# A change to a kernel

A Trainium2 kernel in raw Bass. Each change is traced through the code before it is run; then its result is given, and at the end why.

## The inputs

The reference program's inputs, by name, type and shape:

~~~text
L0_attn_a_x: float32 [2, 1024, 128]
L0_attn_a_time_maa_x: float32 [1, 1, 128]
L0_attn_a_time_maa_w: float32 [1, 1, 128]
L0_attn_a_time_maa_k: float32 [1, 1, 128]
L0_attn_a_time_maa_v: float32 [1, 1, 128]
L0_attn_a_time_maa_r: float32 [1, 1, 128]
L0_attn_a_maa_w1: float32 [128, 128]
L0_attn_a_maa_w2: float32 [4, 32, 128]
L0_attn_a_decay_w1: float32 [128, 64]
L0_attn_a_decay_w2: float32 [64, 128]
L0_attn_a_time_decay: float32 [1, 1, 128]
L0_attn_a_time_faaaa: float32 [1, 16, 1, 1, 8]
L0_attn_a_Wr: float32 [128, 128]
L0_attn_a_Wk: float32 [128, 128]
L0_attn_a_Wv: float32 [128, 128]
L0_attn_a_Wo: float32 [128, 128]
L0_attn_a_ln_g: float32 [128]
L0_attn_a_ln_b: float32 [128]
L0_attn_b_w_qkv: float32 [3072, 128]
L0_attn_b_w_out: float32 [128, 1024]
L0_attn_b_b_out: float32 [128]
L0_ffn_gate_w: float32 [128, 32]
L0_ffn_shared_gate_w: float32 [128, 256]
L0_ffn_shared_up_w: float32 [128, 256]
L0_ffn_shared_down_w: float32 [256, 128]
L0_ffn_routed_gate_w: float32 [32, 128, 256]
L0_ffn_routed_up_w: float32 [32, 128, 256]
L0_ffn_routed_down_w: float32 [32, 256, 128]
~~~

## The kernel

This version passes the check below. Parts that the changes do not touch are left out, as marked.

~~~python
from contextlib import ExitStack
from dataclasses import dataclass
import concourse.bass as bass
from concourse import mybir
F32 = mybir.dt.float32
BF16 = mybir.dt.bfloat16
I32 = mybir.dt.int32
U32 = mybir.dt.uint32
ALU = mybir.AluOpType
ACT = mybir.ActivationFunctionType
AX = mybir.AxisListType.X
P = 128
C = 128
BATCH = 2
SEQ = 1024
TOK = BATCH * SEQ
TILES = TOK // P
CHUNK = 512
CT = CHUNK // P
STEPS = TOK // CHUNK
HALVES = SEQ // CHUNK
# ... lines 22 to 24 left out
HEADS_A = 16
N_A = C // HEADS_A
DECAY = 64
MIX = 32
HEADS_B = 16
D_B = 64
PAIRS = HEADS_B * D_B // P
LEVELS = 5
QK = 3 * CHUNK
TILES_B = QK // P
EXPERTS = 32
INNER = 256
WROW = 2 * INNER + INNER // P * C
SLOT_ROWS = 32
SLOTS = 96
SIDE = P // SLOT_ROWS
# ... lines 41 to 43 left out
HALF_TILES = TILES // 2
TABLE = EXPERTS * HALF_TILES
WARM_FIRST, WARM_BETWEEN = 2, 1
assert SLOTS >= TOK // SLOT_ROWS + EXPERTS - 1 and RUNS % 8 == 0
CONST = {}
# ... lines 49 to 67 left out
def hybrid_block(nc, w, out):
    with ExitStack() as ctx:
        def sb(name, shape, dt=F32):
# ... lines 71 to 73 left out
        psum = ctx.enter_context(nc.psum_tensor("psum", [P, 8 * 512], F32))
        bank = [psum[:, i * 512:i * 512 + 512] for i in range(8)]
# ... lines 76 to 80 left out
        shared_up = sb("shared_up", [P, 2 * INNER])
        shared_down = sb("shared_down", [P, INNER // P * C])
        zeros = sb("zeros", [P, C])
        place_col = sb("place_col", [P, 2])
# ... lines 85 to 90 left out
        stat = sb("stat", [P, 4 * CT])
# ... lines 92 to 98 left out
        def constant(name):
            at, width = CONST[name]
            return const[:, at:at + width]
        ident = constant("ident")
# ... lines 103 to 110 left out
        dve_chain, act_chain, pool_chain = sem("dve_chain"), sem("act_chain"), sem("pool_chain")
# ... lines 112 to 168 left out
        def after(eng, signal, count):
            if count > 0:
                eng.wait_ge(signal, count)
        def turned(columns):
            return columns.rearrange("p (h q j) -> p j q h", q=2, j=4)
        def a_pe(pe):
# ... lines 175 to 263 left out
            def project_y(c):
                pe.wait_ge(s["yn_copied"], c + 1)
                pe.wait_ge(s["diag"], min(c + 2, STEPS))
                after(pe, s["added"], c)
                if c == 0:
                    pe.wait_ge(loaded_turned, TURNED_LOADS * 16)
                for t in range(CT):
                    i = pe.matmul(OB[:, t * C:t * C + C], a_ynt[:, t * P:t * P + P], wo_turned, start=True, stop=True)
                i.then_inc(s["o"], 1)
# ... lines 273 to 303 left out
            def keep_busy_last(n):
                pe.wait_ge(s["kv"], N_A * STEPS)
                for _ in range(n):
                    pe.matmul(WIDE[2][:, :], ident, wrkvo, start=True, stop=True)
            for c in range(STEPS + 1):
                now, next_, later_, back = c < STEPS, c + 1 < STEPS, c + 2 < STEPS, 1 <= c
# ... lines 310 to 322 left out
                    mix_out(c + 1)
                if back:
# ... lines 325 to 336 stand in the diff
                    decay_hidden(c + 1)
                    decay_out(c + 1)
                    project(c + 1, 0)
                else:
                    if now:
# ... lines 342 to 356 left out
                if c == STEPS - 1:
                    pe.wait_ge(s["kv"], N_A * c + HALF + 1)
# ... lines 359 to 364 stand in the diff
                    project_y(c - 1)
        def a_act(act):
            chain = Chain(act, act_chain)
            def norm_x(c):
                act.wait_ge(s["shift"], c + 1)
# ... lines 370 to 491 left out
            for c in range(STEPS + 1):
                now, next_, later_, back = c < STEPS, c + 1 < STEPS, c + 2 < STEPS, 1 <= c
# ... lines 494 to 497 left out
                if c == STEPS:
                    front_copy(act, 0, 1)
# ... lines 500 to 507 stand in the diff
                    decay_log(c + 1)
                if c == STEPS - 1:
# ... lines 510 to 512 left out
                if c == STEPS - 1:
                    front_norm(act, 0, 0)
                if next_:
# ... lines 516 to 531 stand in the diff
                if later_:
                    mix(c + 2)
                if c == 1:
# ... lines 535 to 540 stand in the diff
                pool.tensor_tensor(a_rstd[which][c], a_stats[which][c][:, 1:2 * CT:2], constant("half")[:, 0:CT], ALU.pow)\
                    .then_inc(s[("rstd", "rstd_y")[which]], 1)
# ... lines 543 to 548 left out
            def mixed(c, f):
                pool.wait_ge(s["shifted"], 2 * c + f - 1)
                pool.wait_ge(s["xx"], c + 1)
                pool.tensor_tensor(a_t[f], a_t[f], a_xx, ALU.mult).then_inc(s["tv"], 1)
            def products(c):
                pool.wait_ge(s["rkv"], 3 * c + 3)
                after(pool, s["diag_in"], c)
                pool.tensor_tensor(a_ruk, a_r[c % 2], a_k[c % 2], ALU.mult).then_inc(s["ruk"], 1)
            def weigh(c, m):
                pool.wait_ge(s["state"], N_A * c + m + 1)
                after(pool, s["picked"], 2 * c + (m >= HALF))
                pool.tensor_tensor(a_g[m % HALF], a_r[c % 2], a_state[:, m, 0:CHUNK], ALU.mult).then_inc(s["g"], 1)
            def diagonal(c):
                pool.wait_ge(s["diag"], c + 1)
                pool.tensor_tensor(a_diag, a_diag, a_v[c % 2], ALU.mult).then_inc(s["dv"], 1)
# ... lines 564 to 576 left out
            pool.tensor_copy(later_bf, constant("later")).then_inc(zero_row, 1)
            pool.memset(mask_bf, -1e30).then_inc(masks, 1)
# ... lines 579 to 586 stand in the diff
                    weigh(c, 1)
                if c == STEPS - 1:
                    front_power(pool, 0, 0)
# ... lines 590 to 608 left out
        def a_dve(dve):
# ... lines 610 to 622 left out
            def shift(which, c, seen):
                dve.wait_ge(s[("rstd", "rstd_y")[which]], seen)
                dve.scalar_tensor_tensor(a_shift[which][c], a_stats[which][c][:, 0:2 * CT:2], -1.0, a_rstd[which][c],
                                         ALU.mult, ALU.mult).then_inc(s[("shift", "shift_y")[which]], 1)
# ... lines 627 to 687 left out
            for c in range(STEPS):
# ... lines 689 to 717 left out
                if back:
                    shift(1, c - 1, c)
                if c == STEPS - 1:
                    front_shift(dve, 0, 1)
                for m in range(HALF, N_A):
# ... lines 723 to 738 stand in the diff
        used[0] = 0
        f_gated = [carve(CHUNK) for _ in range(2)]
        f_h = [carve(CHUNK) for _ in range(2)]
# ... lines 742 to 762 left out
        f_picks = [carve(TABLE) for _ in range(2)] + [carve(HALF_TILES)]
# ... lines 764 to 779 left out
        EARLY, EARLY_TILES, EARLY_AT = 2, 2 * CT, used[0] - WROW
        used[0] = EARLY_AT
        f_early_xs = carve(EARLY_TILES * ROW).rearrange("p (i c) -> p i c", c=ROW)
        f_early_xt, f_early_half = carve(EARLY * CHUNK), first_half()
# ... lines 784 to 801 left out
        PER.update(shift=STEPS - 1, xn=STEPS - 1)
        PER.update({n: 2 for n in "ids counts placed".split()})
        PER.update(scored=3)
        PER.update({n: 1 for n in "xn_last slot_col slot_row rows".split()})
        PER.update(shared=4 * STEPS, gated=2 * STEPS, h=2 * STEPS)
        gathered = [sem(f"f_gathered{c}") for c in range(STEPS)]
        scattered, returned = sem("f_scattered"), [sem(f"f_returned{j}") for j in range(4)]
        slot_in, w_slot = [sem(f"f_slot_in{j}") for j in range(8)], [sem(f"f_w_slot{j}") for j in range(6)]
        def front_done(eng, k, name, count):
            if count > 0:
                eng.wait_ge(t[name], PER[name] * k + count)
        def rows_bank(k, c):
            if k == 0:
                return bank[(2, 3, 1, 0)[c]]
            return ring("rows", c, 0) if c < EARLY else bank[c % 2]
# ... lines 817 to 824 stand in the diff
            return col[:, c * width:c * width + width]
        def front_statistics(dve, chain, c, between=lambda: None):
# ... lines 827 to 834 left out
            dve.tensor_scalar(var, var, EPS, None, ALU.add).then_inc(ln_var, 1)
        def front_power(pool, k, c):
            norm_power(pool, c + LN_F[k], f_stats[c][:, 1:2 * CT:2], f_rstd[c])
        def front_shift(dve, k, c):
            dve.wait_ge(ln_rstd, LN_F[k] + c + 1)
            dve.scalar_tensor_tensor(f_shift[c], f_stats[c][:, 0:2 * CT:2], -1.0, f_rstd[c], ALU.mult, ALU.mult)\
               .then_inc(t["shift"], 1)
        def front_norm(act, k, c):
            front_done(act, k, "shift", c + 1)
            for i in range(CT):
                ins = act.activation(rows_of(k, c)[:, i], x_tok[:, c * CHUNK + i * C:c * CHUNK + i * C + C],
                                     ACT.Identity, scale=f_rstd[c][:, i:i + 1], bias=f_shift[c][:, i:i + 1])
            ins.then_inc(t["xn"], 1)
        def front_turn(pe, k, c):
            if c == STEPS - 1:
                front_done(pe, k, "xn_last", 1)
            else:
                front_done(pe, k, "xn", c + 1)
            for i in range(CT):
                mm = pe.transpose(rows_bank(k, c)[:, i * P:i * P + P], rows_of(k, c)[:, i], ident)
            mm.then_inc(t["xt"], 1)
        def front_copy(act, k, c):
            front_done(act, k, "xt", c + 1)
            act.activation(turned_rows(k, c), rows_bank(k, c)[:, :], ACT.Copy).then_inc(t["xt_copied"], 1)
        def front_logits(pe, k, c):
            front_done(pe, k, "xt_copied", c + 1)
            for i in range(CT):
# ... lines 862 to 886 stand in the diff
        def front_score(act, k, part):
            front_done(act, k, "best", 2 * part + 2)
            cols = slice(part * HALF_TILES, part * HALF_TILES + HALF_TILES)
            if part == 0:
                act.activation(f_score[:, cols], f_best[:, cols], ACT.Exp, scale=-1.0).then_inc(t["scored"], 1)
            else:
                act.activation(f_score[:, cols], f_best[:, cols], ACT.Sigmoid).then_inc(t["scored"], 1)
        def front_inverse(dve, chain, k):
            front_done(dve, k, "scored", 1)
            score = f_score[:, 0:HALF_TILES]
            chain(dve.tensor_scalar(score, score, 1.0, None, ALU.add))
            dve.reciprocal(score, score).then_inc(t["scored"], 1)
        def front_scale(pool, k, c):
            front_done(pool, k, "xt", c + 1)
            front_done(pool, k, "scored", 2 if c < EARLY else 3)
            rows = rows_of(k, c)
# ... lines 903 to 925 left out
        def row_numbers(dve, chain, a, part):
            cols = slice(part * HALF_TILES, part * HALF_TILES + HALF_TILES)
            chain(dve.tensor_tensor(a.place, a.place, one_hot_of(part), ALU.mult))
            chain(dve.reduce_sum(f_place_row[:, cols], a.place.rearrange("p (e i) -> p i e", e=EXPERTS), AX))
            dve.tensor_copy(f_row[:, cols], f_place_row[:, cols]).then_inc(t["placed"], 1)
        def first_slots(dve, chain, k):
            a = half_of(k, 0)
            if k == 0:
                front_done(dve, k, "counts", 1)
            else:
                dve.wait_ge(h["logits_in"], EARLY + 1)
            chain(dve.tensor_tensor_scan(a.upto, tile_reset, a.counts, 0.0, ALU.mult, ALU.add))
            whole_slots(dve, chain, a)
            chain(dve.tensor_tensor_scan(a.taken, a.slots, zeros[:, 0:EXPERTS], 0.0, ALU.add, ALU.add))
            chain(dve.tensor_tensor(a.over, by(a.upto)[:, :, HALF_TILES - 1], a.slots, ALU.subtract))
            chain(dve.tensor_tensor(a.first, a.taken, a.slots, ALU.subtract))
        def first_rows(dve, chain, k):
            a = half_of(k, 0)
# ... lines 944 to 953 stand in the diff
            start = by(a.counts)[:, :, 0]
            chain(dve.tensor_tensor(start, start, before.over, ALU.add))
            chain(dve.tensor_tensor_scan(a.upto, tile_reset, a.counts, 0.0, ALU.mult, ALU.add))
            whole_slots(dve, chain, a)
            chain(dve.tensor_tensor_scan(a.taken, a.slots, zeros[:, 0:EXPERTS], before.taken[:, EXPERTS - 1:EXPERTS],
                                         ALU.add, ALU.add))
            chain(dve.tensor_tensor(a.first, a.taken, a.slots, ALU.subtract))
            chain(dve.tensor_tensor(a.jump, a.first, before.taken, ALU.subtract))
            chain(dve.tensor_tensor(a.place, a.upto, a.rank, ALU.add))
            chain(dve.scalar_tensor_tensor(by(a.upto), by(a.place), 0.0, spread(a.jump), ALU.is_ge, ALU.mult))
# ... lines 964 to 973 stand in the diff
                pe.matmul(bank[2 + n][:, :], shared_up[:, n * P:n * P + P], turned_rows(k, c),
                          start=True, stop=True).then_inc(t["shared"], 1)
        def shared_out(pe, k, c):
            front_done(pe, k, "h", 2 * c + 2)
            front_done(pe, k, "down", c)
            front_done(pe, k, "placed", 1)
            for i in range(CT):
                for half in range(2):
                    mm = pe.matmul(bank[6][:, i * C:i * C + C], f_h[half][:, i * P:i * P + P],
                                   shared_down[:, half * C:half * C + C], start=(half == 0), stop=(half == 1))
            mm.then_inc(t["y_shared"], 1)
        def gate_shared(act, k, c, n):
            front_done(act, k, "shared", 4 * c + 2 * n + 1)
            front_done(act, k, "h", 2 * (c - 1) + n + 1)
            act.activation(f_gated[n], bank[2 + n][:, :], ACT.Silu).then_inc(t["gated"], 1)
        def product_shared(dve, k, c):
            front_done(dve, k, "y_shared", c)
            for n in range(2):
                front_done(dve, k, "shared", 4 * c + 2 * n + 2)
                front_done(dve, k, "gated", 2 * c + n + 1)
                dve.tensor_tensor(f_h[n], f_gated[n], bank[4 + n][:, :], ALU.mult).then_inc(t["h"], 1)
        def add_shared(dve, k, c):
            chunk = x_tok[:, c * CHUNK:c * CHUNK + CHUNK]
            front_done(dve, k, "y_shared", c + 1)
            dve.tensor_tensor(chunk, chunk, bank[6][:, :], ALU.add).then_inc(t["down"], 1)
        def f_pe(pe, k):
            def done(eng, name, count):
                if count > 0:
# ... lines 1002 to 1020 stand in the diff
            pe.matmul(bank[7][0:1, 0:P], f_slot_col, ident, start=True, stop=True).then_inc(t["slot_row"], 1)
            shared_out(pe, k, late)
            for c in range(late + 1, STEPS):
                shared_in(pe, k, c)
# ... lines 1025 to 1035 left out
            def turn_in(s):
                pe.wait_ge(slot_in[s % 8], 16 * (RUNS // 8 * k + s // 8 + 1))
                pe.transpose(bank[s % 2][:, 0:P], f_gx[s % 8][:, 0:C], ident).then_inc(t["gx_t"], 1)
# ... lines 1039 to 1053 left out
            def down(s):
                done(pe, "sht", s + 1)
                done(pe, "y_copied", s - 1)
                for half in range(2):
                    for j, weights in enumerate(side_weights(s, 2 * INNER + half * C, C)):
                        rows = slice(half * P + SLOT_ROWS * j, half * P + SLOT_ROWS * j + SLOT_ROWS)
                        mm = pe.matmul(bank[6 + s % 2][SLOT_ROWS * j:SLOT_ROWS * j + SLOT_ROWS, 0:C], f_sht[s % 2][:, rows],
                                       weights, start=(half == 0), stop=(half == 1))
                mm.then_inc(t["y"], 1)
# ... lines 1063 to 1073 left out
        def f_act(act, k):
            def done(eng, name, count):
# ... lines 1076 to 1091 stand in the diff
                for n in range(2):
                    gate_shared(act, k, c, n)
            def copy_in(s):
                done(act, "gx_t", s + 1)
                done(act, "gu", s - 1)
                act.activation(f_gxt[s % 2], bank[s % 2][:, 0:P], ACT.Copy).then_inc(t["gxt"], 1)
            def gate(s):
                done(act, "gu", s + 1)
                done(act, "sh", s - 1)
                act.activation(f_sg[s % 2], bank[2 + s % 2][:, 0:INNER], ACT.Silu).then_inc(t["sg"], 1)
            def copy_y(s):
                done(act, "y", s + 1)
                after(act, returned[s % 4], 16 * (RUNS // 4 * k + s // 4))
                act.activation(f_gy[s % 4], bank[6 + s % 2][:, 0:C], ACT.Copy).then_inc(t["y_copied"], 1)
            def copy_weights(s):
                done(act, "y", s - 4)
                at = act.value_load(f_slot_at[0:1, SIDE * s + 1:SIDE * s + 2], min_val=0, max_val=(EXPERTS - 1) * WROW)
                act.activation(f_w_act[s % 5], experts[:, bass.ds(at, WROW)], ACT.Copy).then_inc(t["w_act"], 1)
# ... lines 1110 to 1122 left out
        def f_dve(dve, chain, k):
            def done(eng, name, count):
                if count > 0:
# ... lines 1126 to 1134 stand in the diff
                ins = dve.tensor_scalar(rows_of(k, c)[:, i], x_tok[:, c * CHUNK + i * C:c * CHUNK + i * C + C],
# ... lines 1136 to 1144 stand in the diff
            product_shared(dve, k, late)
            done(dve, "slot_row", 1)
            chain(dve.tensor_scalar(f_slot_row[0:1, :], bank[7][0:1, 0:SLOTS], float(WROW), None, ALU.mult))
            dve.tensor_copy(f_slot_at[0:1, :], f_slot_row[0:1, :]).then_inc(t["rows"], 1)
# ... lines 1149 to 1157 left out
            def copy_h(s):
                done(dve, "sh_t", s + 1)
                done(dve, "y", s - 1)
                dve.tensor_copy(f_sht[s % 2], bank[4 + s % 2][:, 0:INNER]).then_inc(t["sht"], 1)
            def copy_weights(s):
                done(dve, "y", s - 4)
                at = dve.value_load(f_slot_at[0:1, SIDE * s + 2:SIDE * s + 3], min_val=0, max_val=(EXPERTS - 1) * WROW)
                dve.tensor_copy(f_w_dve[s % 5], experts[:, bass.ds(at, WROW)]).then_inc(t["w_dve"], 1)
# ... lines 1166 to 1181 left out
        def scatter(pool, k, tiles):
            last = tiles[-1] // HALF_TILES
            front_done(pool, k, "scaled", 2 * last + 2)
            front_done(pool, k, "ids", last + 1)
            front_done(pool, k, "placed", last + 1)
            pool.wait_ge(zeroed, 64)
            for i in tiles:
                pool.indirect_dma_start(out=sorted_x[k], out_offset=bass.IndirectOffsetOnAxis(ap=f_row[:, i:i + 1], axis=0),
                                        in_=row_of(k, i), in_offset=None).then_inc(scattered, 16)
        def f_pool(pool, k):
            def done(eng, name, count):
                if count > 0:
                    eng.wait_ge(t[name], PER[name] * k + count)
# ... lines 1195 to 1206 stand in the diff
            def address(s):
                pool.wait_ge(slot_in[s % 8], 16 * (RUNS // 8 * k + s // 8 + 1))
# ... lines 1209 to 1218 left out
        def f_sp(sp, k):
# ... lines 1220 to 1222 left out
            def weights(s):
                done(sp, "y", s - 5)
                at = sp.value_load(f_slot_at[0:1, SIDE * s + 3:SIDE * s + 4], min_val=0, max_val=(EXPERTS - 1) * WROW)
                sp.dma_start(f_w[s % 6], w["experts"][:, bass.ds(at, WROW)]).then_inc(w_slot[s % 6], 16)
# ... lines 1227 to 1254 left out
        b_e = [carve(QK) for _ in range(2)]
        b_y, b_zt, b_rec, b_yn = carve(SEQ), carve(SEQ), carve(SEQ), carve(SEQ)
        b_rz = carve(SEQ // 32)
        b_w, b_wo = [carve(3 * P) for _ in range(2)], [carve(C) for _ in range(2)]
        b_bias = carve(C)
        b_ones = carve(D_B)
        b_bn, b_stats = carve(CT * 6), [carve(2 * CT) for _ in range(STEPS)]
# ... lines 1262 to 1268 stand in the diff
        assert used[0] <= BACK_AT, used[0]
        b_warm = carve(1)
# ... lines 1271 to 1273 left out
        for b in range(BATCH):
            at = 0
            for level in range(1, LEVELS + 1):
                width = SEQ // 2 ** level
                b_pool[b].append(coarse_of[b][0] if level == 1 else coarse_of[b][1][:, at:at + width])
                at += 0 if level == 1 else width
        h = {n: sem("b_" + n) for n in (
            "shift xn xt x pooled packed packed_odd ready coarse proj drained scored subbed turned expd weighed merged summed y_out z_out divided normed o biased "
            "acc logits_in").split()}
        w_in, wo_in, bias_in = [sem(f"b_w_in{r}") for r in range(2)], [sem(f"b_wo_in{r}") for r in range(2)], sem("b_bias_in")
# ... lines 1284 to 1292 stand in the diff
                filled += [("in", n + 1, j) for j in range(IN) if j not in IN_Y]
# ... lines 1294 to 1303 stand in the diff
        S, Y, Z = bank[2:4], bank[4:6], bank[6:8]
        def turned_in(c):
            return Z[c] if c < 2 else ring("turn", c, 0)
        scores_of = psum[:, 2 * 512:4 * 512].rearrange("p (h i k) -> p h i k", h=2, k=D_B)
        FINE, ROUGH = slice(0, 8), slice(8, TILES_B)
        def chunk_of(a, part):
            a = a[:, 0:2 * CHUNK] if part == FINE else a[:, 2 * CHUNK:QK]
            return a.rearrange("p (h i k) -> p h i k", h=2, k=D_B)
# ... lines 1312 to 1334 left out
        def places(r, i):
            if i < 8:
                return [(slice(0, 64), lambda a: a[:, 64 * i:64 * i + 64])]
            if i < 11:
                span, first = (2, 4 * (i - 8)) if i < 10 else (4, 0)
                return [(slice(0, 64), lambda a: a.rearrange("p (g c s) -> p g c s", c=32, s=span)
                         [:, first:first + 4, 16:32, span - 1])]
            found = [(slice(0, 32), lambda a: a.rearrange("p (g c s) -> p g c s", c=32, s=8)[:, :, 16:32, 7]),
                     (slice(32, 48), lambda a: a[:, 256 + 15:512:16])]
            if r == 1:
                found.append((slice(48, 64), lambda a: a[:, 31:512:32]))
            return found
# ... lines 1347 to 1357 left out
        def last_place(r, i, cols):
            return i == TILES_B - 1 and cols.stop == (48, 64)[r]
        def b_pe(pe):
# ... lines 1361 to 1405 left out
            def values(n):
                b = n // PAIRS
                for i in range(TILES_B):
# ... lines 1409 to 1414 left out
                    if i % 4 == 3:
                        mm.then_inc(h["proj"], 1)
            def scores(n, part):
# ... lines 1418 to 1423 left out
                for head in range(2):
                    rows = slice(head * D_B, head * D_B + D_B)
                    mask = mask_bf[rows, rough * 64:rough * 64 + 64].unsqueeze(1).to_broadcast([D_B, count, 64])
                    pe.matmul(S[head][:, 0:64 * count], pair_bf[rows, :], mask, start=True, stop=False)
                for i in range(part.start, part.stop):
                    for r in range(2):
                        for head in range(2):
                            rows = slice(head * D_B, head * D_B + D_B)
                            at = (i - part.start) * 64
# ... lines 1433 to 1438 stand in the diff
                pe.wait_ge(h["expd"], 2 * n + rough + 1)
                pe.wait_ge(h["drained"], IN * n + (8 if rough else 7))
# ... lines 1441 to 1444 left out
                for i in range(part.start, part.stop):
                    for head in range(2):
                        for r in range(2):
                            rows, out = slice(64 * r, 64 * r + 64), slice(64 * head, 64 * head + 64)
                            for cols, place in places(r, i):
                                mm = pe.matmul(place(Y[r][out]), b_v[n % 2][rows, i, out], e[rows, head, i - part.start, cols],
                                               start=(i == 0), stop=last_place(r, i, cols))
                mm.then_inc(h["weighed"], 1)
            def add_weights(n):
                pe.wait_ge(h["merged"], MERGES * n + MERGES)
                after(pe, h["z_out"], n)
                for head in range(2):
                    for r in range(2):
                        rows, out = slice(64 * r, 64 * r + 64), slice(64 * head, 64 * head + 64)
                        mm = pe.matmul(Z[r][out], b_ones[rows], b_e[n % 2][rows, head * CHUNK:head * CHUNK + CHUNK],
                                       start=True, stop=True)
                mm.then_inc(h["summed"], 1)
            def project_out(n):
                pe.wait_ge(wo_in[n % 2], 16 * (n // 2) + 16)
# ... lines 1464 to 1472 stand in the diff
            turn_x(0)
            keep_busy(1)
# ... lines 1475 to 1485 left out
            for n in range(UNITS + 1):
                new, now, old = n + 1 < UNITS, n < UNITS, n >= 1
# ... lines 1488 to 1511 left out
                        count_tokens(pe, 1, 0)
                if n in (2, 3):
# ... lines 1514 to 1530 stand in the diff
                for t in range(CT):
                    i = act.activation(b_norm[c][:, t * C:t * C + C], x_tok[:, c * CHUNK + t * C:c * CHUNK + t * C + C],
# ... lines 1533 to 1575 left out
            def copy_places():
                front_done(act, 1, "counts", 1)
                act.activation(b_low[:, 0:2 * TABLE], ring("place", 0, 0)[:, 0:2 * TABLE], ACT.Copy).then_inc(h["logits_in"], 1)
# ... lines 1579 to 1590 left out
            for n in range(UNITS + 1):
                new, now, old = n + 1 < UNITS, n < UNITS, n >= 1
                if old:
                    copy_y(n - 1)
# ... lines 1595 to 1601 stand in the diff
                if new:
                    for j in range(4, IN):
# ... lines 1604 to 1606 left out
                for kind, c, j in AMONG.get(n, []):
                    if kind == "rows":
                        front_copy(act, 1, c)
                    elif kind == "logits":
                        copy_logits(c)
                    else:
# ... lines 1613 to 1621 stand in the diff
                    pack(1)
        def b_dve(dve, chain):
            def statistics(c):
                chain(add_experts(dve, 0, c))
                for t in range(CT):
                    i = dve.bn_stats(b_bn[:, 6 * t:6 * t + 6], x_tok[:, c * CHUNK + t * C:c * CHUNK + t * C + C])
                chain(i)
                for t in range(CT):
                    i = dve.bn_aggr(b_stats[c][:, 2 * t:2 * t + 2], b_bn[:, 6 * t:6 * t + 6])
                chain(i)
                var = b_stats[c][:, 1:2 * CT:2]
                dve.tensor_scalar(var, var, EPS, None, ALU.add).then_inc(ln_var, 1)
# ... lines 1634 to 1639 left out
            def shift(c):
                dve.wait_ge(ln_rstd, LN_B + c + 1)
                dve.scalar_tensor_tensor(b_shift[c], b_stats[c][:, 0:2 * CT:2], -1.0, b_rstd[c], ALU.mult, ALU.mult)\
                   .then_inc(h["shift"], 1)
# ... lines 1644 to 1653 left out
            def soften(n, part):
# ... lines 1655 to 1665 left out
                cols = slice(0, 2 * CHUNK) if part == FINE else slice(2 * CHUNK, QK)
                dve.transpose(b_e[n % 2][:, cols], b_s[:, cols]).then_inc(h["turned"], 1)
            def divide(n):
                dve.wait_ge(h["summed"], n + 1)
                dve.transpose(b_zt, psum[:, 6 * 512:8 * 512]).then_inc(h["z_out"], 1)
                dve.wait_ge(h["z_out"], n + 1)
# ... lines 1672 to 1679 left out
            def gather_out(n, j):
                dve.wait_ge(h["biased"], n // PAIRS + 1)
                dve.wait_ge(h["o"], 2 * n + j + 1)
                at = n // PAIRS * SEQ + j * CHUNK
                part = slice(at, at + CHUNK)
# ... lines 1685 to 1691 stand in the diff
                    dve.wait_ge(h["drained"], IN * n + 2 * which + 2)
                    if which == 0:
# ... lines 1694 to 1713 left out
            pool_rest(0)
            coarsen(0)
# ... lines 1716 to 1721 stand in the diff
                if n == 1:
                    dve.wait_ge(h["packed"], 1)
# ... lines 1724 to 1745 stand in the diff
                if n + 1 < UNITS:
# ... lines 1747 to 1769 stand in the diff
                    pool.tensor_tensor(whole, whole, some, ALU.add).then_inc(h["merged"], 1)
# ... lines 1771 to 1778 left out
            def pool_first(c):
# ... lines 1780 to 1782 left out
                pool.tensor_tensor(to, two[:, :, :, 0], two[:, :, :, 1], ALU.add).then_inc(h["pooled"], 1)
            def pool_rest(b):
                for level in range(2, LEVELS + 1):
                    pool.wait_ge(h["pooled"], pooled_up_to(level - 1, b))
                    two = b_pool[b][level - 2].rearrange("p (n two) -> p n two", two=2)
                    pool.tensor_tensor(b_pool[b][level - 1], two[:, :, 0], two[:, :, 1], ALU.add).then_inc(h["pooled"], 1)
# ... lines 1789 to 1802 left out
            for n in range(UNITS):
# ... lines 1804 to 1822 left out
                for j in range(2):
                    part = slice(j * CHUNK, j * CHUNK + CHUNK)
# ... lines 1825 to 1841 stand in the diff
                  .then_inc(w_in[n % 2], 16)
            def out_weights_in(n):
                sp.dma_start(b_wo[n % 2], w["w_out"][n % PAIRS]).then_inc(wo_in[n % 2], 16)
            sp.dma_start(b_bias, w["b_out"].to_broadcast([P, C])).then_inc(bias_in, 16)
# ... lines 1846 to 1938 left out
        at, width = CONST[name]
# ... lines 1940 to 1996 left out
~~~

## The check

Each version is built for the chip and then run in the instruction-level simulator with its race detector on. The run must end, and the outputs must be finite and agree with the reference within bounds. A version can fail by a data race, a semaphore race, a deadlock, NaN or inf, wrong values, a read of memory that it has not written, or a refusal by the build. The simulator fills memory that was never written with NaN and refuses most reads of bytes that still belong to an earlier tile. The race detector takes semaphore waits and drains, with what follows from them, as order. Queue order serves between TensorE's matmuls and transposes, except in the row-tile case below; on another engine it does not order a compute instruction's write after an earlier compute instruction's read, whatever the distance. It also counts as data races, when nothing orders them, two engines on one PSUM bank and 32-partition quadrant, reads included; two matmuls from different row tiles of one tiling mode into one bank and quadrant; and two Pool instructions in which different Q7 cores both read or both write the same 16 partitions, the cores being counted from each operand's start partition. A wait on an engine's compute instruction covers its earlier compute instructions. Most reads of SBUF or PSUM bytes last written under another tensor's name are refused, padding included.

## Change 1, to the kernel above

~~~diff
--- before.py
+++ after.py
@@ -325,12 +325,13 @@
                     turn_y(c - 1)
                 if next_ and c < 2:
                     keep_busy(c, 2 - c)
-                if c >= 2:
+                if 2 <= c < STEPS:
                     project_y(c - 2)
                 if c == STEPS:
+                    shared_in(pe, 0, 0)
+                    front_turn(pe, 0, 2)
                     pe.wait_ge(s["y"], STEPS)
                     count_tokens(pe, 0, 0)
-                    shared_in(pe, 0, 0)
                 if now:
                     spread_rows(c, 1)
                 if next_:
@@ -359,6 +360,7 @@
                     front_turn(pe, 0, 0)
                     keep_busy_last(1)
                     pe.wait_ge(loaded_later, LATER_LOADS * 16)
+                    project_y(c - 1)
                     front_logits(pe, 0, 0)
                     front_turn(pe, 0, 1)
                 if c == STEPS:
@@ -500,8 +502,7 @@
                 if back:
                     copy_y(c - 1)
                 if c == STEPS:
-                    front_score(act, 0, 0)
-                    act.activation(stat[:, 0:1], zeros[:, 0:1], ACT.Silu)
+                    front_norm(act, 0, 2)
                 if next_:
                     shift_mixed(c + 1)
                     hidden(c + 1)
@@ -516,16 +517,16 @@
                     projected(c + 1, 0)
                 if back:
                     norm_y(c - 1)
-                if c == STEPS - 1:
-                    front_norm(act, 0, 1)
                 if c == STEPS:
-                    gate_shared(act, 0, 0, 0)
+                    front_score(act, 0, 0)
+                    front_copy(act, 0, 2)
                 if next_:
                     projected(c + 1, 1)
                     copy_diagonal(c)
                 if back:
                     copy_back(c - 1)
                 if c == STEPS:
+                    gate_shared(act, 0, 0, 0)
                     gate_shared(act, 0, 0, 1)
                 if next_:
                     projected(c + 1, 2)
@@ -535,6 +536,7 @@
                     masks_in()
                 if c == STEPS - 1:
                     front_copy(act, 0, 0)
+                    front_norm(act, 0, 1)
         def a_pool(pool):
             def power(which, c, seen):
                 pool.wait_ge(s[("var", "var_y")[which]], seen)
@@ -579,8 +581,8 @@
             for c in range(STEPS + 1):
                 now, next_, later_, back = c < STEPS, c + 1 < STEPS, c + 2 < STEPS, 1 <= c
                 if c == STEPS:
+                    front_power(pool, 0, 2)
                     power(1, c - 1, c)
-                    front_power(pool, 0, 2)
                 if now:
                     products(c)
                     weigh(c, 0)
@@ -723,16 +725,15 @@
                     scan(c, m)
                 if c == 0:
                     own_rows()
-            route(dve, chain, 0, 0, 2)
-            statistics(1, STEPS - 1)
             add_output(STEPS - 2)
-            front_inverse(dve, chain, 0)
-            shift(1, STEPS - 1, STEPS)
             dve.wait_ge(s["added"], STEPS - 1)
             front_statistics(dve, chain, STEPS - 2)
+            route(dve, chain, 0, 0, 1)
+            front_shift(dve, 0, 2)
+            statistics(1, STEPS - 1)
+            route(dve, chain, 0, 1, 1, lambda: shift(1, STEPS - 1, STEPS))
             first_slots(dve, chain, 0)
-            front_shift(dve, 0, 2)
-            first_rows(dve, chain, 0)
+            front_inverse(dve, chain, 0)
             add_output(STEPS - 1)
             dve.wait_ge(s["added"], STEPS)
             return chain
@@ -817,8 +818,8 @@
         def logits_bank(k, c, chunks=1):
             if k == 1 and c < EARLY:
                 return ring("logits", c, 0)[:, 0:CT * EXPERTS]
-            at = c % 2 * CT * EXPERTS
-            return (bank[0] if k == 1 else bank[(2, 1)[c // 2]])[:, at:at + chunks * CT * EXPERTS]
+            at = c % 2 * CT * EXPERTS if k == 1 else 0
+            return (bank[0] if k == 1 else rows_bank(k, c))[:, at:at + chunks * CT * EXPERTS]
         def half_of(k, part):
             return f_half1 if part else f_half0 if k == 0 else f_half_early
         def part_of(col, c, width=CT):
@@ -862,25 +863,29 @@
                 mm = pe.matmul(logits_bank(k, c)[:, i * EXPERTS:i * EXPERTS + EXPERTS],
                                turned_rows(k, c)[:, i * P:i * P + P], gate_w[:, :], start=True, stop=True)
             mm.then_inc(t["logits"], 1)
-        def route(dve, chain, k, c, chunks):
+        def route(dve, chain, k, c, chunks, between=lambda: None):
+            width = chunks * CT * EXPERTS
             if k == 1 and c < EARLY:
                 dve.wait_ge(h["logits_in"], c + chunks)
-                logit, picks = b_low[:, 0:TABLE], b_picks
+                logit, picks = b_low[:, c * CT * EXPERTS:c * CT * EXPERTS + width], b_picks
             else:
                 front_done(dve, k, "logits", c + chunks)
-                logit, picks = logits_bank(k, c, 2), f_picks
-            wide_shape = [P, chunks * CT, EXPERTS]
+                logit, picks = logits_bank(k, c, chunks), f_picks
+            shape = [P, chunks * CT, EXPERTS]
             logit = logit.rearrange("p (i e) -> p i e", e=EXPERTS)
             best = f_best[:, c * CT:c * CT + chunks * CT]
-            wide = lambda a: a.unsqueeze(2).to_broadcast(wide_shape)
-            is_best, key = (a.rearrange("p (i e) -> p i e", e=EXPERTS) for a in picks[0:2])
-            falling = constant("expert_rank").unsqueeze(1).to_broadcast(wide_shape)
+            wide = lambda a: a.unsqueeze(2).to_broadcast(shape)
+            is_best, key = (a[:, 0:width].rearrange("p (i e) -> p i e", e=EXPERTS) for a in picks[0:2])
+            rank = picks[2][:, 0:chunks * CT]
+            falling = constant("expert_rank").unsqueeze(1).to_broadcast(shape)
             chain(dve.reduce_max(best, logit, AX))
             chain(dve.tensor_tensor(is_best, logit, wide(best), ALU.is_ge))
             chain(dve.tensor_tensor(key, is_best, falling, ALU.mult))
-            chain(dve.reduce_max(picks[2], key, AX))
-            dve.tensor_tensor(one_hot_of(c // 2).rearrange("p (e i) -> p i e", e=EXPERTS), falling, wide(picks[2]),
-                              ALU.is_equal).then_inc(t["best"], chunks)
+            chain(dve.reduce_max(rank, key, AX))
+            between()
+            at = c % 2 * CT
+            dve.tensor_tensor(one_hot_of(c // 2).rearrange("p (e i) -> p i e", e=EXPERTS)[:, at:at + chunks * CT, :],
+                              falling, wide(rank), ALU.is_equal).then_inc(t["best"], chunks)
             front_done(dve, k, "best", c + chunks)
         def one_hot_of(part):
             return f_one_hot[:, part * TABLE:part * TABLE + TABLE]
@@ -944,10 +949,6 @@
             chain(dve.tensor_tensor(a.place, a.upto, a.rank, ALU.add))
             chain(dve.tensor_tensor(by(a.place), by(a.place), spread(a.first), ALU.add))
             row_numbers(dve, chain, a, 0)
-            chain(dve.tensor_scalar(a.cmp[:, 0:EXPERTS], a.taken, place_col[:, 1:2], None, ALU.is_le))
-            chain(dve.reduce_sum(a.cmp[:, EXPERTS:], a.cmp[:, 0:EXPERTS], AX))
-            chain(dve.scalar_tensor_tensor(a.cmp[:, EXPERTS:], a.cmp[:, EXPERTS - 1:EXPERTS], -float(EXPERTS), a.cmp[:, EXPERTS:],
-                                           ALU.mult, ALU.add))
         def second_places(dve, chain, k):
             before, a = half_of(k, 0), half_of(k, 1)
             front_done(dve, k, "counts", 2)
@@ -964,10 +965,14 @@
             chain(dve.tensor_tensor(a.place, a.place, a.upto, ALU.add))
             chain(dve.tensor_tensor(by(a.place), by(a.place), spread(before.taken), ALU.add))
             row_numbers(dve, chain, a, 1)
+            chain(dve.tensor_scalar(before.cmp[:, 0:EXPERTS], before.taken, place_col[:, 1:2], None, ALU.is_le))
+            chain(dve.reduce_sum(before.cmp[:, EXPERTS:], before.cmp[:, 0:EXPERTS], AX))
+            chain(dve.scalar_tensor_tensor(before.cmp[:, EXPERTS:], before.cmp[:, EXPERTS - 1:EXPERTS], -float(EXPERTS), before.cmp[:, EXPERTS:],
+                                           ALU.mult, ALU.add))
             chain(dve.tensor_scalar(before.cmp[:, 0:EXPERTS], a.taken, place_col[:, 1:2], None, ALU.is_le))
             chain(dve.reduce_sum(f_slot_col, before.cmp, AX))
             dve.tensor_scalar(f_slot_col, f_slot_col, EXPERTS - 1.0, None, ALU.min).then_inc(t["slot_col"], 1)
-        LATE = (1, 2)
+        LATE = (1, 1)
         def shared_in(pe, k, c):
             front_done(pe, k, "h", 2 * c)
             for n in (0, 2, 1, 3):
@@ -1002,19 +1007,18 @@
                     eng.wait_ge(t[name], PER[name] * k + count)
             late = LATE[k]
             if k == 0:
-                front_turn(pe, k, 2)
                 front_logits(pe, k, 2)
+                for _ in range(4):
+                    pe.matmul(rows_bank(k, 3)[:, :], ident, shared_up[:, :], start=True, stop=True)
                 front_turn(pe, k, 3)
                 front_logits(pe, k, 3)
                 shared_out(pe, k, 0)
             else:
-                shared_out(pe, k, 0)
-                shared_in(pe, k, 1)
                 front_turn(pe, k, 2)
                 front_turn(pe, k, 3)
                 front_logits(pe, k, 2)
                 front_logits(pe, k, 3)
-                shared_out(pe, k, 1)
+                shared_out(pe, k, 0)
             count_tokens(pe, k, 1)
             shared_in(pe, k, late)
             done(pe, "slot_col", 1)
@@ -1076,16 +1080,12 @@
                 if count > 0:
                     eng.wait_ge(t[name], PER[name] * k + count)
             if k == 0:
-                front_norm(act, k, 2)
-                front_copy(act, k, 2)
                 front_copy(act, k, 3)
             else:
                 gate_shared(act, k, 0, 0)
+                front_norm(act, k, 2)
                 gate_shared(act, k, 0, 1)
-                front_norm(act, k, 2)
-                gate_shared(act, k, 1, 0)
                 front_copy(act, k, 2)
-                gate_shared(act, k, 1, 1)
                 front_copy(act, k, 3)
             front_score(act, k, 1)
             for c in range(LATE[k], STEPS):
@@ -1126,9 +1126,10 @@
                     eng.wait_ge(t[name], PER[name] * k + count)
             if k == 0:
                 front_statistics(dve, chain, 3)
-                product_shared(dve, k, 0)
+                first_rows(dve, chain, k)
             else:
                 row_ids(dve, k)
+                first_rows(dve, chain, k)
             c = STEPS - 1
             dve.wait_ge(ln_rstd, LN_F[k] + STEPS)
             for i in range(CT):
@@ -1136,9 +1137,12 @@
                                         f_stats[c][:, 2 * i:2 * i + 1], f_rstd[c][:, i:i + 1], ALU.subtract, ALU.mult)
             ins.then_inc(t["xn_last"], 1)
             if k == 1:
-                add_shared(dve, k, 0)
-                product_shared(dve, k, 1)
-            route(dve, chain, k, 2, 2)
+                product_shared(dve, k, 0)
+                route(dve, chain, k, 2, 2)
+            else:
+                route(dve, chain, k, 2, 1)
+                product_shared(dve, k, 0)
+                route(dve, chain, k, 3, 1)
             late = LATE[k]
             add_shared(dve, k, late - 1)
             second_places(dve, chain, k)
@@ -1195,12 +1199,12 @@
             if k == 0:
                 front_scale(pool, k, 0)
                 front_scale(pool, k, 1)
-                scatter(pool, k, range(0, 2))
                 front_power(pool, k, 3)
-                scatter(pool, k, range(2, HALF_TILES))
+                scatter(pool, k, range(0, HALF_TILES))
             else:
                 front_power(pool, k, 2)
                 front_power(pool, k, 3)
+                scatter(pool, k, range(0, HALF_TILES))
             front_scale(pool, k, 2)
             front_scale(pool, k, 3)
             scatter(pool, k, range(HALF_TILES, TILES))
@@ -1262,7 +1266,7 @@
         b_rstd, b_shift = ([carve(CT) for _ in range(STEPS)] for _ in range(2))
         assert used[0] <= EARLY_AT, (used[0], EARLY_AT)
         b_low = arena[:, used[0]:EARLY_AT]
-        b_picks = [b_low[:, TABLE:2 * TABLE], f_early_half["upto"], b_low[:, 2 * TABLE:2 * TABLE + HALF_TILES]]
+        b_picks = [b_low[:, TABLE:TABLE + CT * EXPERTS], b_low[:, TABLE + CT * EXPERTS:2 * TABLE], b_low[:, 2 * TABLE:2 * TABLE + CT]]
         f_half_early = Half(place=b_low[:, TABLE:2 * TABLE], counts=b_low[:, 0:TABLE], rank=b_low[:, TABLE:2 * TABLE],
                             **f_early_half)
         b_norm = [b_y[:, 0:CHUNK], b_y[:, CHUNK:SEQ]] + [carve(CHUNK) for _ in range(2)]
@@ -1284,9 +1288,9 @@
         UNITS = BATCH * PAIRS
         IN, IN_Y = 8, (2, 3)
         MERGES = LEVELS
-        SCATTERED_FIRST = 5
-        AMONG = {PAIRS + 3: [("rows", 0, 0), ("rows", 1, 0)], PAIRS + 4: [("logits", 0, 0), ("logits", 1, 0)],
-                 PAIRS + 5: [("place", 0, 0)]}
+        LAST = UNITS - 1
+        AMONG = {PAIRS + 3: [("rows", 0, 0)], PAIRS + 4: [("rows", 1, 0), ("logits", 0, 0)], PAIRS + 5: [("logits", 1, 0)],
+                 PAIRS + 6: [("place", 0, 0)]}
         filled = []
         for n in range(-1, UNITS + 1):
             if n + 1 < UNITS:
@@ -1294,10 +1298,12 @@
             filled += AMONG.get(n, [])
             if n in (2, 3):
                 filled += [("turn", n, 0)]
-            if n >= 1:
+            if 1 <= n < UNITS:
                 filled += [("out", n - 1, j) for j in range(2)]
         turn_of = {f: i for i, f in enumerate(filled)}
         def ring(kind, n, j):
+            if kind == "out" and n == LAST:
+                n = LAST - 1
             if kind == "in" and j in IN_Y:
                 return Y[j - IN_Y[0]]
             return bank[turn_of[kind, n, j] % 2]
@@ -1433,6 +1439,18 @@
                             mm = pe.matmul(S[head][64 * r:64 * r + 64, at:at + 64], qk_block(b_q, i, r)[rows],
                                            qk_block(b_k, i, r)[rows], start=False, stop=(i == part.stop - 1))
                 mm.then_inc(h["scored"], 1)
+            def sum_weights(n, part):
+                e = chunk_of(b_e[n % 2], part)
+                after(pe, h["z_out"], n)
+                for i in range(part.start, part.stop):
+                    for head in range(2):
+                        for r in range(2):
+                            rows, out = slice(64 * r, 64 * r + 64), slice(64 * head, 64 * head + 64)
+                            for cols, place in places(r, i):
+                                mm = pe.matmul(place(Z[r][out]), b_ones[rows], e[rows, head, i - part.start, cols],
+                                               start=(i == 0), stop=last_place(r, i, cols))
+                if part == ROUGH:
+                    mm.then_inc(h["summed"], 1)
             def weighted(n, part):
                 rough = part == ROUGH
                 e = chunk_of(b_e[n % 2], part)
@@ -1464,9 +1482,10 @@
                 for i in range(SEQ // P):
                     if i % 4 == 0:
                         pe.wait_ge(h["normed"], 2 * n + i // 4 + 1)
-                        bank_free("out", n, i // 4)
+                        if n < LAST:
+                            bank_free("out", n, i // 4)
                     mm = pe.matmul(ring("out", n, i // 4)[:, i % 4 * C:i % 4 * C + C], b_yn[:, i * P:i * P + P],
-                                   b_wo[n % 2], start=True, stop=True)
+                                   b_wo[n % 2], start=(n < LAST), stop=(n != LAST - 1))
                     if i % 4 == 3:
                         mm.then_inc(h["o"], 1)
             keep_busy(12)
@@ -1514,17 +1533,21 @@
                     turn_x(n)
                 if now:
                     weighted(n, FINE)
-                if n == UNITS:
+                if n < LAST:
+                    if old:
+                        project_out(n - 1)
+                    weighted(n, ROUGH)
+                    scores(n + 1, FINE)
+                    add_weights(n)
+                elif n == LAST:
+                    weighted(n, ROUGH)
+                    sum_weights(n, FINE)
+                    sum_weights(n, ROUGH)
+                    project_out(n - 1)
+                else:
+                    project_out(n - 1)
                     pe.wait_ge(h["y_out"], UNITS)
                     shared_in(pe, 1, 0)
-                if old:
-                    project_out(n - 1)
-                if now:
-                    weighted(n, ROUGH)
-                if new:
-                    scores(n + 1, FINE)
-                if now:
-                    add_weights(n)
         def b_act(act):
             def norm_x(c):
                 act.wait_ge(h["shift"], c - 1)
@@ -1595,7 +1618,7 @@
                 if new:
                     for j in range(4):
                         drain(n + 1, j)
-                if n == PAIRS + 5:
+                if n == PAIRS + 6:
                     front_score(act, 1, 0)
                 if now:
                     exponents(n, FINE)
@@ -1613,9 +1636,8 @@
                         copy_places()
                 if now:
                     exponents(n, ROUGH)
-                if n == PAIRS + 2:
-                    front_norm(act, 1, 0)
-                    front_norm(act, 1, 1)
+                if n in (PAIRS + 2, PAIRS + 3):
+                    front_norm(act, 1, n - PAIRS - 2)
                 if n in (1, 2):
                     norm_x(n + 1)
                 if n == 6:
@@ -1685,7 +1707,7 @@
                 dve.tensor_tensor(x_tok[:, part], x_tok[:, part], ring("out", n, j)[:, :], ALU.add)\
                    .then_inc(h["acc"], 1)
             def sums_of(n, c, between=lambda: None):
-                dve.wait_ge(h["acc"], 2 * n + c % HALVES + 1)
+                dve.wait_ge(h["acc"], 2 * min(n, LAST - 1) + c % HALVES + 1)
                 front_statistics(dve, chain, c, between)
             def coarsen(n):
                 for which, a in enumerate((b_q, b_k)):
@@ -1716,6 +1738,8 @@
             for n in range(0, UNITS + 1):
                 if n < UNITS:
                     soften(n, FINE)
+                if n == LAST:
+                    soften(n, ROUGH)
                 if n == 0:
                     statistics(2)
                     statistics(3)
@@ -1724,22 +1748,20 @@
                     dve.wait_ge(h["packed_odd"], 1)
                 if n >= 1:
                     divide(n - 1)
-                if n == PAIRS + 5:
+                if n == PAIRS + 6:
                     front_inverse(dve, chain, 1)
-                if n == PAIRS + 6:
-                    first_rows(dve, chain, 1)
                 if n == UNITS:
-                    product_shared(dve, 1, 0)
-                if n < UNITS:
+                    first_slots(dve, chain, 1)
+                if n < LAST:
                     soften(n, ROUGH)
                 if n == 0:
                     shift(2)
                     shift(3)
-                if n >= 1:
+                if n >= 1 and n != LAST:
                     gather_out(n - 1, 0)
                 if n == UNITS:
                     sums_of(n - 1, 2)
-                if n >= 1:
+                if n >= 1 and n != LAST:
                     gather_out(n - 1, 1)
                 if n == UNITS:
                     sums_of(n - 1, 3, lambda: front_shift(dve, 1, 2))
@@ -1747,23 +1769,20 @@
                     coarsen(n + 1)
                 if n == PAIRS:
                     sums_of(n - 1, 0)
-                    sums_of(n - 1, 1)
                 if n == PAIRS + 1:
+                    sums_of(PAIRS - 1, 1)
                     front_shift(dve, 1, 0)
+                if n == PAIRS + 2:
                     front_shift(dve, 1, 1)
                 if n == PAIRS + 3:
                     early_row_ids(dve)
-                if n == PAIRS + 4:
-                    route(dve, chain, 1, 0, 2)
-                if n == PAIRS + 5:
-                    first_slots(dve, chain, 1)
-            dve.wait_ge(h["acc"], 2 * UNITS)
+                if n in (PAIRS + 4, PAIRS + 5):
+                    route(dve, chain, 1, n - PAIRS - 4, 1)
+            dve.wait_ge(h["acc"], 2 * LAST)
         def b_pool_engine(pool):
             def merge(n):
                 pool.wait_ge(h["expd"], 2 * n + 2)
                 pool.wait_ge(h["weighed"], 2 * n + 1)
-                if n == UNITS - 1:
-                    pool.wait_ge(scattered, 16 * (TILES + SCATTERED_FIRST))
                 for j, (whole, some) in enumerate(merged_columns(b_e[n % 2])):
                     if j:
                         pool.wait_ge(h["merged"], MERGES * n + j)
@@ -1825,17 +1844,12 @@
                     pool.wait_ge(h["divided"], 2 * n + j + 1)
                     after(pool, h["o"], 2 * (n - 1) + j + 1)
                     pool.tensor_tensor(b_yn[:, part], b_y[:, part], b_rec[:, part], ALU.mult).then_inc(h["normed"], 1)
-                if n + 1 < UNITS:
+                if n + 1 < LAST:
                     merge(n + 1)
-                if n in (PAIRS + 4, PAIRS + 5, PAIRS + 6):
+                if n == PAIRS + 5:
                     pool.wait_ge(h["merged"], MERGES * (n + 2))
-                if n == PAIRS + 4:
                     front_scale(pool, 1, 0)
                     front_scale(pool, 1, 1)
-                if n == PAIRS + 5:
-                    scatter(pool, 1, range(0, SCATTERED_FIRST))
-                if n == PAIRS + 6:
-                    scatter(pool, 1, range(SCATTERED_FIRST, HALF_TILES))
         def b_sp(sp):
             def weights_in(n):
                 sp.dma_start(b_w[n % 2].rearrange("p (n c) -> p n c", c=P), w["w_qkv"][n % PAIRS])\
~~~

### Trace

1. Hunks in order.
- PE, part A: `project_y(2)` moves into trip 3. At c=4, `shared_in(pe,0,0)` and `front_turn(pe,0,2)` move ahead of the `s["y"]` wait and `count_tokens`.
- ACT, part A: `front_norm(2)`, `front_score`, `front_copy(2)` and the gates are reordered.
- Pool: `front_power(2)` goes before `power`.
- DVE tail: one route of two chunks becomes two routes of one chunk, with `between`. The inverse comes later and `first_rows` leaves.
- `logits_bank`, k=0: bank 2 for chunks 0 and 1 becomes `rows_bank(k, c)`, so banks 2, 3, 1, 0.
- `route`: widths follow `chunks`. The place comparisons move to `second_places`. `LATE` becomes (1, 1).
- `f_pe`, `f_act`, `f_dve`, `f_pool`: reordered, with four filler matmuls into bank 0.
- `b_picks` shrinks. `LAST`, `AMONG` and `ring("out")` change.
- `sum_weights` is new. `project_out` accumulates over units 14 and 15.
- Part B, all engines but SP: reordered; one merge, one `gather_out` and some waits go.

2. `project_y(2)` in trip 3. It needs `yn_copied` 3, and ACT runs `copy_back(2)` in trip 3 before `front_copy(act, 0, 0)`. It also needs `added` 2. `project_y` runs for 0 at c=2, 1 and 2 at c=3, and 3 at c=4, so `o` counts chunks 0 to 3 in order. `add_output(2)` now heads the DVE tail and waits on nothing from the routes. No cycle shows.

3. `shared_in(pe,0,0)` at c=4. Its first line is `front_done(pe, k, "h", 2 * c)`. With c=0 the count is 0, and `front_done` skips the wait. It then runs `for n in (0, 2, 1, 3):` with `pe.matmul(bank[2 + n][:, :], ...)`, writing banks 2, 4, 3, 5 with no other wait. Who still uses banks 2 and 3? Under the new `logits_bank`, `front_logits(0,0)` writes bank 2 and `front_logits(0,1)` writes bank 3. The call for chunk 1 is in left-out lines, but the new route reads its bank.

4. Readers of those banks. `route(dve, chain, 0, 0, 1)` reads bank 2 in `reduce_max` and in the `is_ge` operation. `route(dve, chain, 0, 1, 1, ...)` does the same on bank 3. Their completion is published as `best` 1 and 2. Formerly `count_tokens(pe, 0, 0)` stood before `shared_in`; its body is left out, but it consumes the one-hot of both chunks. Now it follows `shared_in`. Is PE held by something earlier?

5. Just before `shared_in` at c=4, PE runs `turn_y(3)`. `keep_busy` needs `next_`, and `project_y(c - 2)` is now excluded, so nothing else stands between them. The waits of `turn_y` are left out. Two readings are possible: it turns y to token rows for the statistics, or it turns normalized y back.

6. The order on ACT separates the readings. At c=4 ACT runs `copy_y(3)`, `front_norm(2)`, `norm_y(3)`, `front_score(0)`, `front_copy(2)`, then `copy_back(3)`. `copy_y` before `norm_y` and `copy_back` after it fit two turns: copied y is turned, its token statistics taken, and the normalized rows turned back later. The explicit `pe.wait_ge(s["y"], STEPS)` after `turn_y(3)` also fits a PE that has not yet waited for normalization.

7. Under that reading `statistics(1, STEPS - 1)` needs `turn_y(3)`. DVE issues `route(0,1)` only after those statistics. So `turn_y(3)` cannot have waited for `route(0,1)` without a cycle, and `shared_in` follows it at once. The write of bank 3 for n=1 is then unordered with the DVE reads of the chunk 1 logits. Bank 2 has the same gap against `route(0,0)`: `front_turn(pe, 0, 2)` does wait for `front_shift(2)`, behind that route, but it comes after `shared_in`.

8. Would the other reading close it? If `turn_y(3)` waited for `norm_y(3)`, that would need `shift(1, 3)`, which `between` places after both logit reads, and order would follow. The `s["y"]` wait and the late `copy_back` speak against this, though the deciding line is left out. The Trainium skill's page on PSUM says a TensorE write and a VectorE read on one bank and quadrant at once collide. Different columns do not help: `shared_in` writes all 512 columns over the 128 logit columns.

9. Fillers in `f_pe`: `pe.matmul(rows_bank(k, 3)[:, :], ident, shared_up...)` writes bank 0, then `front_turn(3)` overwrites it on the same queue. `ident` is 128 columns and `shared_up` is 512 wide, so the shapes fit. Earlier readers of bank 0 are in omitted lines.

10. Route shapes. For one chunk `width` is 4*32=128. The one-hot slice is `[:, at:at+4, :]` of the (i, e) view, at 0 or 4, matching `[P, 4, 32]`. For chunks=2 at c=2, `at` is 0 and it covers all 8 tiles. `b_picks` gives 128, 128 and 4 columns, enough for the one-chunk routes. These close.

11. Part B counts, UNITS=16, LAST=15. `merge` runs for 0 to 14. Pool's wait at n=13 asks for MERGES*15=75, after `merge(14)`. `add_weights` runs through 14, and `sum_weights(15, ROUGH)` supplies `summed` 16. `gather_out` runs for 0 to 13 and then 15, so `acc` ends at 30 = 2*LAST. `sums_of(15, 2)` and `sums_of(15, 3)` want 29 and 30. These close.

12. `sum_weights`: PE waits for `z_out` 15 from `divide(14)`. DVE puts `soften(15, ROUGH)` before it, which needs scores. Row halves r=0 and r=1 write Z[0] and Z[1], so different row tiles use different banks. Starts happen at i=0 only, and the bank-wide clearing lets later columns overwrite first.

13. `project_out`: `start=(n < LAST), stop=(n != LAST - 1)`. For n=14, i=0 to 3 write columns 0, 128, 256, 384 of one bank, each with start. The PSUM page says `first_mm` clears the bits of the whole 2 KiB bank on the written quadrants. After i=3 only columns 384 to 511 keep set bits. For n=15 start is False: i=0 to 2 find clear bits and overwrite unit 14's product, and only i=3 adds. The second bank does the same with i=4 to 7. `gather_out(14)` is gone, so three quarters of unit 14's output is lost. On the chip this is certain from printed lines and gives wrong values.

14. Weighing. The lost sum of step 13 is certain on the chip, but it lies at the end of part B. The bank 2 and 3 conflict of steps 3 to 8 comes at the end of part A, and the race detector reports it while running. It rests on the left-out waits of `turn_y`, whose role is strongly suggested by the ACT order and the `s["y"]` wait. The forecast is that the version fails first by a PSUM data race between `shared_in` on TensorE and the logit reads of `route` on VectorE, with the fault of step 13 as the alternative.

Verdict before the run: it fails with a data race (chance of passing: 3 in 100).

### Result

The version failed with a data race.

~~~text
PsumBankConflict: PSUM bank conflict (core 0): PE WRITE(psum) and the earlier DVE READ(psum) both use PSUM bank 2, partitions 0-31, and nothing orders them: the earlier instruction is DVE instruction #194 and engine PE is only synchronized with DVE instructions through #182.
Prior Instruction I-10015 : DVE TensorTensor wait:S[dve_chain]>=35 out=[dt.float32@arena_set+12926:[[23808, 128], [1, 128]]] in=[dt.float32@psum_set+1024:[[4096, 128], [1, 128]], dt.float32@arena_set+23496:[[23808, 128], [1, 4], [0, 32]]] op=AluOpType.is_ge  update:S[dve_chain]++1
Current Instruction I-1297 :  PE Matmult out=[dt.float32@psum_set+1024:[[4096, 128], [1, 512]]] in=[dt.float32@arena_set+5483:[[23808, 128], [1, 512]], dt.float32@shared_up_set:[[512, 128], [1, 128]]] start_tensor_calc=True stop_tensor_calc=True tile_size=(128, 128) tile_position=(0, 0)  update:S[f_shared]++1
~~~

## Why change 1 failed

Another version passed the same check. Against the failing version:

~~~diff
--- before.py
+++ after.py
@@ -328,7 +328,9 @@
                 if 2 <= c < STEPS:
                     project_y(c - 2)
                 if c == STEPS:
+                    front_done(pe, 0, "best", 1)
                     shared_in(pe, 0, 0)
+                    front_done(pe, 0, "best", 2)
                     front_turn(pe, 0, 2)
                     pe.wait_ge(s["y"], STEPS)
                     count_tokens(pe, 0, 0)
@@ -362,6 +364,7 @@
                     pe.wait_ge(loaded_later, LATER_LOADS * 16)
                     project_y(c - 1)
                     front_logits(pe, 0, 0)
+                    pe.wait_ge(s["state"], N_A * STEPS)
                     front_turn(pe, 0, 1)
                 if c == STEPS:
                     project_y(c - 1)
@@ -813,7 +816,7 @@
                 eng.wait_ge(t[name], PER[name] * k + count)
         def rows_bank(k, c):
             if k == 0:
-                return bank[(2, 3, 1, 0)[c]]
+                return bank[(2, 1, 1, 0)[c]]
             return ring("rows", c, 0) if c < EARLY else bank[c % 2]
         def logits_bank(k, c, chunks=1):
             if k == 1 and c < EARLY:
@@ -1485,7 +1488,8 @@
                         if n < LAST:
                             bank_free("out", n, i // 4)
                     mm = pe.matmul(ring("out", n, i // 4)[:, i % 4 * C:i % 4 * C + C], b_yn[:, i * P:i * P + P],
-                                   b_wo[n % 2], start=(n < LAST), stop=(n != LAST - 1))
+                                   b_wo[n % 2], start=(n < LAST - 1 or n < LAST and i % 4 == 0),
+                                   stop=(n < LAST - 1 or n == LAST and i % 4 == 3))
                     if i % 4 == 3:
                         mm.then_inc(h["o"], 1)
             keep_busy(12)
~~~

In trip c == STEPS, the change puts `shared_in(pe, 0, 0)` before `count_tokens(pe, 0, 0)`. Its only printed wait, `front_done(pe, k, "h", 2 * c)`, is skipped at c = 0. I-1297 is its n = 0 matmul: 512 columns from psum column 1024, which is bank 2. The new `logits_bank` gives chunk 0 `rows_bank(0, 0)`, also bank 2. I-10015 is the `is_ge` of `route(dve, chain, 0, 0, 1)`, reading 128 columns there. It is DVE #194; PE is ordered only through #182.

The deciding rule is in the check and the PSUM page: two engines on one bank and quadrant need an order.

The repair's `front_done(pe, 0, "best", 1)` orders the matmul behind that route, a cure. Chunk 1 moves from bank 3 to bank 1, so `shared_in`'s n = 1 write misses its logits. `best` 2 precedes the turn of chunk 2 into bank 1, and the `state` wait likely frees bank 1 first. In the passing kernel `count_tokens` came first and likely waited for `best`; its body is left out.

A chip would be exposed too: the matmul can overwrite unread logits, and an overlap raises `PSUM_COLLISION` with wrong reads. Not run.

The trace in hindsight. The forecast was right, by the real cause. Steps 3 and 7 decided it: no `h` wait at c = 0, and bank 2 unordered with `route(0,0)`. Steps 4 to 8 rested on left-out bodies of `count_tokens` and `turn_y`; the result settles the doubt of step 8 for bank 2. The bank 3 pair of step 7 is likely but not named by the message.

Step 13's second fault follows from the PSUM page for a chip: each of unit 14's four starts in a bank (eight over two banks) clears the whole bank's bits, so there only columns 384 to 511 would accumulate. The failing version did not show it before the race. The passing version lacks it: unit 14 starts only at `i % 4 == 0`, and unit 15 never starts.

To carry over. When a matmul is moved ahead of another call, list every reader of the banks it writes, under the changed bank map, and find the wait that orders each. When two products are to be summed in one bank, count the `start=True` matmuls in that bank: each clears the bits of the whole bank on the quadrants written.
